# A change to a kernel

A Trainium2 kernel in raw Bass. Each change is traced through the code before it is run; then its result is given, and at the end why.

## The inputs

The reference program's inputs, by name, type and shape:

~~~text
x: float32 [64, 64, 128]
ctx_1024: float32 [64, 64, 128]
L0_attn_Wq: float32 [128, 64]
L0_attn_Wk: float32 [128, 16]
L0_attn_Wv: float32 [128, 32]
L0_attn_Wp: float32 [128, 128]
L0_attn_bp: float32 [128]
L0_xattn_igate_kernel: float32 [384, 8]
L0_xattn_igate_bias: float32 [8]
L0_xattn_fgate_kernel: float32 [384, 8]
L0_xattn_fgate_bias: float32 [8]
L0_xattn_outnorm_weight: float32 [8, 16]
L0_ffn_ternary_weight: int32 [128, 128]
L0_ffn_bias: float32 [128]
L0_ffn_act_scale: float32 []
L1_attn_Wqkv_w: float32 [384, 128]
L1_attn_Wqkv_b: float32 [384]
L1_attn_out_w: float32 [128, 128]
L1_attn_out_b: float32 [128]
L1_xattn_w_q: float32 [128, 128]
L1_xattn_b_q: float32 [128]
L1_xattn_w_k: float32 [128, 128]
L1_xattn_b_k: float32 [128]
L1_xattn_w_v: float32 [128, 128]
L1_xattn_b_v: float32 [128]
L1_xattn_w_o: float32 [128, 128]
L1_xattn_b_o: float32 [128]
L1_ffn_Wg: float32 [8, 128]
L1_ffn_W1: float32 [8, 341, 128]
L1_ffn_W2: float32 [8, 341, 128]
L1_ffn_W3: float32 [8, 128, 341]
~~~

## The kernel

This version passes the check below. Parts that the changes do not touch are left out, as marked.

~~~python
from contextlib import ExitStack
import concourse.bass as bass
from concourse import mybir
ALU = mybir.AluOpType
ACT = mybir.ActivationFunctionType
AX = mybir.AxisListType
F32 = mybir.dt.float32
BF16 = mybir.dt.bfloat16
U32 = mybir.dt.uint32
P = 128
SEQ = 64
TPC = 4
CW = TPC * P
NCH = 8
NT = NCH * TPC
# ... lines 16 to 26 left out
W_Q, W_CQ, W_K, W_CK, W_V, W_BV, W_O, W_BO, W_N = 0, 256, 512, 768, 896, 1024, 1152, 1408, 1536
# ... lines 28 to 35 left out
class Chain:
    def __init__(self, eng, sem):
        self.eng, self.sem, self.base, self.n = eng, sem, 0, 0
    def at(self, base):
        self.base, self.n = base, 0
    def link(self, ins):
        ins.then_inc(self.sem, 1)
        self.n += 1
        self.eng.wait_ge(self.sem, self.base + self.n)
def over_chunks(eng, chain, lens, prologue, body, epilogue=None):
    first, each = lens
    if chain:
        chain.at(0)
    prologue()
    body(0, 0, True)
    if chain:
        assert chain.n == first, (chain.n, first)
    with eng.Fori(0, (NCH - 2) // 2) as it:
        for u in range(2):
            if chain:
                chain.at(it * (2 * each) + (u * each + first))
            body(it * 2 + (1 + u), (1 + u) % 2, True)
            if chain:
                assert chain.n == each, (chain.n, each)
    if chain:
        chain.at((NCH - 2) * each + first)
    body(NCH - 1, (NCH - 1) % 2, False)
    if epilogue:
        epilogue()
def behind(c, u, i, lag, steps, what):
    k = i - lag
    if k >= 0:
# ... lines 68 to 73 stand in the diff
NP_ = len(MP)
MSLOT = {(0, 1): "x", (1, 0): "pre", (2, 0): "cum", (2, 1): "a", (3, 0): "v", (3, 1): "m"}
class Attn:
    def __init__(self, name, reps, scale, mask, kv_ctx, first):
        self.name, self.reps, self.scale, self.mask, self.kv_ctx, self.first = name, reps, scale, mask, kv_ctx, first
        self.steps = reps * TPC
        self.on_dve = ("k0", "k1", "v", "q0", "q1") if first else ("v",) if reps > 1 else ("v", "q1")
        self.phases = ["x"] + (["ctx"] if first else []) + ["k0", "k1", "v", "q0", "q1"]
        if reps > 1:
            self.slots = {(0, 1): "x", (1, 0): "k0", (2, 1): "out", (3, 0): "k1", (4, 0): "v", (5, 0): "q0", (6, 0): "q1"}
        else:
            self.slots = {(0, 1): "x", (1, 0): "k0", (1, 1): "k1", (2, 0): "v", (2, 1): "out", (3, 0): "q0", (3, 1): "q1"}
            if first:
                self.slots.update({(0, 0): "x", (0, 1): "ctx"})
        def order(prev, more):
            uses = []
            for i in range(self.steps):
                for at in (0, 1):
                    ph = self.slots.get((i, at))
                    if ph == "out" and prev or ph not in (None, "out") and more:
                        uses.append(ph)
            return uses
        self.orders = {"first": order(False, True), "mid": order(True, True), "last": order(True, False)}
    def base(self, c):
        n = len(self.phases)
# ... lines 99 to 101 left out
    def use(self, c, key):
        kind = "first" if is_first(c) else "last" if isinstance(c, int) and c == NCH - 1 else "mid"
        return self.base(c) + self.orders[kind].index(key)
    def prep(self, c, phase):
        if is_first(c):
            return self.phases.index(phase)
        return self.use(c - 1, phase)
    def tail(self):
        return self.base(NCH - 1) + len(self.orders["last"])
def decoder(nc, x_in, ctx_in, c32, c16, attn_w, ml_w, ffn_w, ffn_t, ffn_s, moe_g, moe_w1, moe_w2, moe_w3, out):
# ... lines 112 to 114 left out
    with ExitStack() as stack:
# ... lines 116 to 121 left out
        wts = [sb(f"wts{i}", [P, W_N]) for i in range(3)]
# ... lines 123 to 149 left out
        rstd = sb("rstd", [P, NT])
# ... lines 151 to 154 left out
        psX = stack.enter_context(nc.psum_tensor("psX", [P, CW], F32))
# ... lines 156 to 190 left out
        ctx_st = [vm[:, i, :, :, :].rearrange("p t j k -> p (t j k)")[:, 0:CW] for i in range(2)]
# ... lines 192 to 199 left out
        stages = [Attn("a0", 1, 0.5, 1, False, True),
                  Attn("a1", 3, 8 ** -0.5, 0, False, False),
                  Attn("a2", 1, 8 ** -0.5, None, True, False)]
        S = {}
        for st in stages:
            S[st.name] = {k: sem(f"{st.name}_{k}") for k in (
                "x_in0", "x_in1", "staged", "x_norm", "x_kept", "mix_full", "mix_free", "k_spread0", "k_spread1", "score", "shifted", "prob",
                "recip", "scaled", "turned", "turned_out", "ctx_full", "ctx_done", "stat", "rstd", "dve")}
        M = {k: sem(f"m_{k}") for k in (
            "x_norm", "x_kept", "mix_full", "mix_free", "k_spread0", "k_spread1", "gate_abs", "gate_exp", "gate_ln", "gate_lf",
            "score", "decay", "prod", "turned", "turned_out", "ctx_full", "ctx_done", "nm", "enm", "a_up", "cum_up",
            "pool", "summed", "stat", "rstd", "dve", "var")}
        F = {k: sem(f"f_{k}") for k in (
            "x_norm", "x_kept", "x_turned", "quant", "out", "taken", "stat", "rstd", "dve")}
        G = {k: sem(f"g_{k}") for k in (
            "x_norm", "x_kept", "x_turned", "x_up", "logit", "logit_up", "shift", "exp", "w_in", "h1", "sil", "h2", "hid",
            "out", "taken", "var", "rstd", "dve", "normed", "stored", "fin")}
# ... lines 217 to 220 left out
        def _(sp):
            for dst, src in ((cst, c32), (wts[0], attn_w[0]), (cmask, c16)):
                sp.dma_start(dst[:, :], src).then_inc(w_first, 16)
            raw = [vm[:, i, :, :, :].rearrange("p t j k -> p (t j k)")[:, 0:CW].rearrange("p (n d) -> p n d", n=TPC)
                   for i in range(2)]
            def keys(st, c, u):
                s = S[st.name]
                need(sp, s["score"], c * (2 * st.steps) - 2 * st.steps)
                sp.wait_ge(s["mix_free"], st.prep(c, "k1") + 1)
                for hh in range(8):
                    rows = slice(16 * hh, 16 * hh + 16)
                    sp.dma_start(kbd[u][rows, :, hh, :], kd[rows, u, :, :]).then_inc(s[f"k_spread{u}"], 16)
            def load(st, c, u):
                s = S[st.name]
                if not (isinstance(c, int) and c < 2):
                    sp.wait_ge(s["mix_full"], st.prep(c - 2, "ctx") + 1)
                    sp.wait_ge(s["x_kept"], c * 2 - 2)
                sp.dma_start(xs[:, u, :].rearrange("p (n d) -> p n d", n=TPC),
                             x_t[:, bass.ts(c, TPC), :]).then_inc(s[f"x_in{u}"], 16)
                sp.dma_start(raw[u], ctx_t[:, bass.ts(c, TPC), :]).then_inc(s[f"x_in{u}"], 16)
            st = stages[0]
            load(st, 0, 0)
            load(st, 1, 1)
            for dst, src in ((wts[1], attn_w[1]), (wts[2], attn_w[2]), (mlw, ml_w), (ffw, ffn_w), (fft, ffn_t), (mog, moe_g), (w3, moe_w3)):
                sp.dma_start(dst[:, :], src).then_inc(w_in, 16)
            sp.dma_start(scl[:, 0:1], ffn_s).then_inc(w_in, 16)
            sp.wait_ge(zeroed, ZEROED)
            keys(st, 0, 0)
            load(st, 2, 0)
            keys(st, 1, 1)
            load(st, 3, 1)
            keys(st, 2, 0)
            with sp.Fori(0, (NCH - 4) // 2) as it:
                for u in range(2):
                    load(st, it * 2 + (4 + u), u)
                    keys(st, it * 2 + (3 + u), 1 - u)
            keys(st, NCH - 1, 1)
            sp.wait_ge(S["a0"]["score"], 2 * stages[0].steps * NCH)
            def ml_keys(c, u):
                need(sp, M["score"], (c - 1) * TPC)
                for h in range(8):
                    rows = slice(16 * h, 16 * h + 16)
                    sp.dma_start(kbd[u][rows, 0, h, :], ctxT[rows, bass.ts(c, CW)]).then_inc(M[f"k_spread{u}"], 16)
# ... lines 264 to 272 stand in the diff
            sp.dma_start(w2v, moe_w2).then_inc(G["w_in"], 16)
            def store(c):
                sp.wait_ge(G["normed"], c + 1)
                sp.dma_start(out_t[:, bass.ts(c, TPC), :],
                             xres[:, bass.ts(c, TPC), :]).then_inc(G["stored"], 16)
            with sp.Fori(0, NCH) as c:
                store(c)
            sp.wait_ge(G["stored"], 16 * NCH)
        @block.gpsimd
        def _(g):
# ... lines 283 to 285 left out
            def rstd_of(c, stat, done):
                g.wait_ge(stat, c + 1)
                g.tensor_tensor(rstd[:, bass.ts(c, TPC)], mv[:, bass.ts(c, TPC), 1], cst[:, C_HALF:C_HALF + TPC],
                                ALU.pow).then_inc(done, 1)
            def keep(c, u, s, bias):
                g.wait_ge(s["x_norm"], c + 1)
                dst = xres[:, bass.ts(c, TPC), :]
                src = xs[:, u, :].rearrange("p (n d) -> p n d", n=TPC)
                if bias is None:
                    g.tensor_copy(dst, src).then_inc(s["x_kept"], 1)
                else:
                    g.tensor_tensor(dst, src, spread(bias.unsqueeze(1), [P, TPC, P]), ALU.add).then_inc(s["x_kept"], 1)
            def stage(c, u, dst, free, done):
                if free is not None:
                    g.wait_ge(*free)
                g.tensor_copy(dst[u], ctxT[:, bass.ts(c, CW)]).then_inc(done, 1)
            def later_operands():
                g.wait_ge(w_in, N_W)
                for i in (1, 2):
                    g.tensor_scalar(wts[i][:, W_K:W_V], wts[i][:, W_K:W_V], stages[i].scale, None, ALU.mult).then_inc(scaled, 1)
                g.tensor_tensor(mlw[:, 16:32], mlw[:, 16:32], mlw[:, 32:48], ALU.add).then_inc(scaled, 1)
                g.tensor_scalar(fftf[:, :], fft[:, :], -1.0, None, ALU.add).then_inc(tern_f, 1)
                g.wait_ge(S["a0"]["mix_full"], stages[0].prep(NCH - 1, "ctx") + 1)
                g.memset(vm[:, :, :, :, :], 0.0).then_inc(M["cum_up"], 1)
                g.wait_ge(M["cum_up"], 1)
# ... lines 311 to 326 stand in the diff
                                    spread(bias.unsqueeze(1), [P, TPC, P]), ALU.add).then_inc(s["x_kept"], 2)
                def divide(n, i):
                    g.wait_ge(s["recip"], n + 1)
                    for h in range(HALVES):
                        p = prob[i % 2][:, h * CW:(h + 1) * CW].rearrange("p (a k) -> p a k", a=8)
                        g.tensor_tensor(p, p, spread(recip[i % 2][:, 8 * h:8 * h + 8].unsqueeze(2), [P, 8, SEQ]),
                                        ALU.mult).then_inc(s["scaled"], 1)
                def body(c, u, more):
                    for i in range(st.steps):
                        behind(c, u, i, 1, st.steps, lambda n, uu, k: divide(n, k))
                        if i == 0 and more:
                            if st.first:
                                keep_first(c + 1, 1 - u)
                            else:
                                if st.kv_ctx:
                                    stage(c + 1, 1 - u, ctx_st, None if is_first(c) else (s["mix_full"], st.base(c)), s["staged"])
                                keep(c + 1, 1 - u, s, bias)
                        if i == 3 and not is_first(c):
                            rstd_of(c - 1, s["stat"], s["rstd"])
                    if st.first and not more:
# ... lines 347 to 352 stand in the diff
            chain = Chain(g, M["pool"])
            def ml_finish(c, u):
# ... lines 355 to 360 left out
                g.wait_ge(M["x_kept"], c + 1)
                g.tensor_tensor(xres[:, bass.ts(c, TPC), :], h3, xres[:, bass.ts(c, TPC), :], ALU.add).then_inc(M["summed"], 1)
                rstd_of(c, M["stat"], M["rstd"])
            def ml_body(c, u, more):
                if more:
                    stage(c + 1, 1 - u, kvst, None if is_first(c) else (M["mix_full"], (c + 1) * NP_), M["a_up"])
                    keep(c + 1, 1 - u, M, None)
                if not is_first(c):
                    ml_finish(c - 1, 1 - u)
            g.wait_ge(S["a0"]["mix_free"], stages[0].prep(NCH - 1, "ctx") + 1)
            for u in range(2):
                g.wait_ge(S["a0"][f"k_spread{u}"], 128 * NCH // 2)
            over_chunks(g, chain, (0, 3), lambda: [stage(0, 0, kvst, None, M["a_up"]), keep(0, 0, M, None)],
                        ml_body, lambda: ml_finish(NCH - 1, 1))
            def ff_body(c, u, more):
                if more:
# ... lines 377 to 385 stand in the diff
        @block.tensor
        def _(pe):
# ... lines 388 to 392 left out
            def values(src, wv):
                for t in range(TPC):
                    for h2 in range(2):
                        for b in range(2):
                            o = t * P + b * SEQ
# ... lines 398 to 404 stand in the diff
                    if ph == "x":
                        if st.first:
                            pe.wait_ge(s[f"x_in{u}"], of_parity(c, u, 32))
                        else:
                            pe.wait_ge(s["x_norm"], c + 1)
                        mm = turn_chunk(u, xs[:, u, :])
                    elif ph == "ctx":
                        mm = turn_chunk(u, ctx_st[u])
                    elif ph[0] in "kq":
                        if st.first and ph[0] == "k" and is_first(c):
                            pe.wait_ge(w_scaled, 1)
                        w = (W_K if ph[0] == "k" else W_Q) + P * int(ph[1])
                        src = ctxT[:, bass.ts(c, CW)] if st.kv_ctx and ph[0] == "k" else xT[:, u, :]
                        mm = pe.matmul(psX[:, :], wt[:, w:w + P], src, start=True, stop=True)
                    else:
                        if st.kv_ctx:
# ... lines 421 to 426 stand in the diff
                    if not (is_first(c) and i < 2):
                        pe.wait_ge(s["prob"], n - 1)
# ... lines 429 to 439 left out
                    for h in range(HALVES):
                        if i == 0:
                            pe.wait_ge(s["mix_free"], st.prep(c, f"q{h}") + 1)
# ... lines 443 to 447 left out
                        mm.then_inc(s["score"], 1)
# ... lines 449 to 455 left out
                def mix(n, u, i, c=None):
                    if i == 0:
                        pe.wait_ge(s["mix_free"], st.prep(c, "v") + 1)
# ... lines 459 to 467 left out
                def project(u, steps, use):
                    need(pe, s["mix_free"], use)
                    pe.wait_ge(s["ctx_done"], steps)
                    for t in range(TPC):
                        for h in range(HALVES):
                            mm = pe.matmul(psX[:, t * P:(t + 1) * P], q[:, u, h, t * P:(t + 1) * P],
                                           wt[:, W_O + h * P:W_O + (h + 1) * P], start=h == 0, stop=h == 1)
                    mm.then_inc(s["mix_full"], 1)
                def slot(c, u, i, at, more):
                    ph = st.slots.get((i, at))
                    if ph == "out" and not is_first(c):
                        project(1 - u, c * st.steps, st.use(c, "out"))
                    elif ph not in (None, "out") and more:
                        prepare(c + 1, 1 - u, ph)
                def body(c, u, more):
                    for i in range(st.steps):
                        score(c, u, i)
                        behind(c, u, i, 3, st.steps, lambda n, uu, k: mix(n, uu, k, c))
                        slot(c, u, i, 0, more)
                        behind(c, u, i, 2, st.steps, lambda n, uu, k: turn(n, k))
# ... lines 488 to 499 stand in the diff
                need(pe, M["mix_free"], n)
                if ph == "x":
                    pe.wait_ge(M["x_norm"], c + 1)
                    mm = turn_chunk(u, xs[:, u, :])
                elif ph == "v":
                    mm = values(kvst[u], cst[:, C_PV:C_PV + P])
                elif ph == "pre":
                    pe.wait_ge(M["a_up"], c + 1)
                    for t in range(TPC):
                        o = psX[:, t * 16:(t + 1) * 16]
                        pe.matmul(o, xT[:, u, t * P:(t + 1) * P], mlw[:, 0:16], start=True, stop=False)
                        mm = pe.matmul(o, kvst[u][:, t * P:(t + 1) * P], mlw[:, 16:32], start=False, stop=True)
                elif ph == "cum":
                    pe.wait_ge(M["gate_lf"], c + 1)
                    mm = pe.matmul(psX[:, 0:32], cst[:, C_CUM:C_CUM + P], lf.rearrange("p t g -> p (t g)"), start=True, stop=True)
                elif ph == "a":
                    mm = pe.transpose(psX[0:32, 0:P], agate, ident)
                else:
                    mm = pe.transpose(psX[:, 0:P], gT[:, P:2 * P], ident)
                mm.then_inc(M["mix_full"], 1)
            def ml_score(c, u, t):
# ... lines 521 to 523 left out
                if t == 0:
                    pe.wait_ge(M["mix_free"], (c + 1) * NP_ - 2)
# ... lines 526 to 540 left out
                if t == 0:
                    pe.wait_ge(M["mix_free"], (c + 1) * NP_)
                mm = pe.matmul(dec, ident, spread(negM[u][:, t, :].unsqueeze(2), [P, 8, SEQ]), start=False, stop=True,
                          skip_group_check=True)
                mm.then_inc(M["score"], 1)
# ... lines 546 to 558 left out
            def ml_body(c, u, more):
                for i in range(TPC):
                    ml_score(c, u, i)
                    behind(c, u, i, 1, TPC, lambda n, uu, k: ml_turn(n, k))
                    if more and (i, 0) in MSLOT:
                        ml_prepare(c + 1, 1 - u, MSLOT[i, 0])
                    behind(c, u, i, 2, TPC, ml_mix)
                    if more and (i, 1) in MSLOT:
                        ml_prepare(c + 1, 1 - u, MSLOT[i, 1])
# ... lines 568 to 573 left out
            over_chunks(pe, None, (0, 0), lambda: [ml_prepare(0, 0, ph) for ph in MP], ml_body, ml_epilogue)
            pe.wait_ge(tern_f, 1)
            pe.wait_ge(M["mix_free"], NCH * NP_)
            pe.transpose(psX[:, 0:P], fftf[:, :], ident).then_inc(tern_T, 1)
            def ff_turn(c, u):
                pe.wait_ge(F["x_norm"], c + 1)
                if not (isinstance(c, int) and c < 2):
                    pe.wait_ge(F["quant"], c - 1)
                for t in range(TPC):
                    mm = pe.transpose(psS[u][:, t * P:(t + 1) * P], xs[:, u, t * P:(t + 1) * P], ident)
                mm.then_inc(F["x_turned"], 1)
            def ff_body(c, u, more):
                pe.wait_ge(F["quant"], c + 1)
                need(pe, F["taken"], c)
                for t in range(TPC):
                    mm = pe.matmul(psV[:, t * P:(t + 1) * P], xT[:, u, t * P:(t + 1) * P], ffT[:, :], start=True, stop=True)
                mm.then_inc(F["out"], 1)
# ... lines 591 to 598 stand in the diff
                    pe.wait_ge(G["x_up"], (c - 1) * 2)
                for t in range(TPC):
                    mm = pe.transpose(psS[u][:, t * P:(t + 1) * P], xs[:, u, t * P:(t + 1) * P], ident)
                mm.then_inc(G["x_turned"], 1)
            def g_body(c, u, more):
                pe.wait_ge(G["x_up"], c * 2 + 1)
                need(pe, G["logit_up"], c)
                for t in range(TPC):
                    mm = pe.matmul(psX[:, t * NEXP:(t + 1) * NEXP], xT[:, u, t * P:(t + 1) * P], mog[:, :], start=True, stop=True)
# ... lines 608 to 614 stand in the diff
            def hidden(c, k, first):
                e, p = divmod(k, 3)
                n = c * NU + k
# ... lines 618 to 643 left out
            expert_chunk(0, True)
            with pe.Fori(1, NCH) as c:
                expert_chunk(c, False)
# ... lines 647 to 653 stand in the diff
                        return
                    act.wait_ge(s["mix_full"], st.prep(c, ph) + 1)
                    if ph == "x":
                        ins = act.copy(xT[:, u, :], psX[:, :])
                    elif ph == "ctx":
                        ins = act.copy(ctxT[:, bass.ts(c, CW)], psX[:, :])
                    elif ph[0] == "k":
                        h = int(ph[1])
                        if h == 0 and not (isinstance(c, int) and c < 2):
                            act.wait_ge(s[f"k_spread{u}"], of_parity(c - 2, u, 128))
                        o = W_CK + h * SEQ
                        ins = act.activation(kd[:, u, h, :], psX[:, :], ACT.Identity, bias=wt[:, o:o + 1])
                    else:
                        h = int(ph[1])
                        for b in range(2):
                            o = W_CQ + (h * 2 + b) * SEQ
                            ins = act.activation(
                                q[:, u, h, :].rearrange("p (t b k) -> p t b k", t=TPC, b=2)[:, :, b, :],
# ... lines 672 to 677 stand in the diff
                    if not (is_first(c) and i < 2):
                        act.wait_ge(s["turned"], n - 1)
                    act.activation(prob[i % 2], psS[i % 2][:, :], ACT.Exp).then_inc(s["prob"], 1)
# ... lines 681 to 694 left out
                def slot(c, u, i, at, more):
                    ph = st.slots.get((i, at))
                    if more and ph not in (None, "out"):
                        prepare(c + 1, 1 - u, ph)
                def body(c, u, more):
                    for i in range(st.steps):
                        behind(c, u, i, 3, st.steps, context)
                        slot(c, u, i, 0, more)
                        behind(c, u, i, 2, st.steps, lambda n, uu, k: turned(n, k, is_first(c) and k < 2))
                        exps(c, i)
# ... lines 705 to 715 stand in the diff
                n = c * NP_ + MP.index(ph)
                if ph == "x":
                    act.wait_ge(M["mix_full"], n + 1)
                    act.copy(xT[:, u, :], psX[:, :]).then_inc(M["mix_free"], 1)
                elif ph == "pre":
                    act.wait_ge(M["gate_abs"], c + 1)
                    act.activation(flog, fabs, ACT.Exp).then_inc(M["gate_exp"], 1)
                    act.wait_ge(M["gate_exp"], c + 1)
                    act.activation(flog, flog, ACT.Ln, bias=1.0).then_inc(M["gate_ln"], 1)
                elif ph == "m":
                    act.wait_ge(M["nm"], c + 1)
                    act.activation(enm[u], enm[u], ACT.Exp).then_inc(M["enm"], TPC)
# ... lines 728 to 732 left out
            def ml_decay(c, t):
                n = c * TPC + t
                act.wait_ge(M["score"], n + 1)
# ... lines 736 to 738 left out
            def ml_body(c, u, more):
                for i in range(TPC):
                    ml_decay(c, i)
                    behind(c, u, i, 1, TPC, lambda n, uu, k: ml_turned(n, k, is_first(c) and k < 2))
                    for ph in (("x",), ("pre",), (), ("m",))[i]:
                        if more:
# ... lines 745 to 752 stand in the diff
                act.copy(ctxT[:, bass.ts(c, CW)], psS[u][:, 0:CW]).then_inc(G["x_up"], 1)
            g_body(0, 0)
            with act.Fori(0, 3) as it:
                for u in range(2):
                    g_body(it * 2 + (1 + u), (1 + u) % 2)
            g_body(NCH - 1, 1)
# ... lines 759 to 773 left out
        def _(dve):
            dve.memset(kbd[0][:, :, :, :], 0.0).then_inc(zeroed, 1)
            dve.wait_ge(w_first, 48)
            dve.tensor_scalar(wts[0][:, W_K:W_V], wts[0][:, W_K:W_V], stages[0].scale, None, ALU.mult).then_inc(w_scaled, 1)
            dve.wait_ge(zeroed, ZEROED)
            def normalise(c, u, s, prev):
                dve.wait_ge(prev, c + 1)
                if not (isinstance(c, int) and c < 2):
                    dve.wait_ge(s["x_kept"], c - 1)
                for t in range(TPC):
                    n = c * TPC + t
                    ins = dve.tensor_scalar(xs[:, u, t * P:(t + 1) * P], xres[:, n, :], mv[:, n, 0:1],
                                            rstd[:, bass.ts(n, 1)], ALU.subtract, ALU.mult)
                ins.then_inc(s["x_norm"], 1)
# ... lines 788 to 798 left out
            def values_out(u, wv, s):
                src = psX[:, :].rearrange("p (t b j d) -> p t b j d", t=TPC, b=2, j=8)
                for h2 in range(2):
                    rows = slice(h2 * SEQ, (h2 + 1) * SEQ)
                    for b in range(2):
                        o = h2 * 16 + b * 8
                        bv = wv[rows, h2 * SEQ:(h2 + 1) * SEQ].rearrange("p (j d) -> p j d", j=8)
# ... lines 806 to 814 stand in the diff
                    if ph not in st.on_dve:
                        return
                    dve.wait_ge(s["mix_full"], st.prep(c, ph) + 1)
                    if ph[0] == "k":
                        h = int(ph[1])
                        if h == 0 and not (isinstance(c, int) and c < 2):
                            dve.wait_ge(s[f"k_spread{u}"], of_parity(c - 2, u, 128))
                        ck = wt[:, W_CK + h * SEQ:W_CK + (h + 1) * SEQ]
                        dve.tensor_tensor(kd[:, u, h, :].rearrange("p (b k) -> p b k", b=8),
                                          psX[:, :].rearrange("p (b k) -> p b k", b=8),
                                          spread(ck.unsqueeze(1), [P, 8, SEQ]), ALU.add).then_inc(s["mix_free"], 1)
                    elif ph[0] == "q":
                        h = int(ph[1])
                        for b in range(2):
                            o = W_CQ + (h * 2 + b) * SEQ
                            cq = wt[:, o:o + SEQ]
                            ins = dve.scalar_tensor_tensor(
                                q[:, u, h, :].rearrange("p (t b k) -> p t b k", t=TPC, b=2)[:, :, b, :],
                                psX[:, :].rearrange("p (t b k) -> p t b k", t=TPC, b=2)[:, :, b, :],
                                cst[:, C_MB + b:C_MB + b + 1], spread(cq.unsqueeze(1), [P, TPC, SEQ]), ALU.mult, ALU.add)
# ... lines 835 to 840 stand in the diff
                        dve.wait_ge(s["score"], c * (2 * st.steps) + (2 * i + h + 1))
                        ins = dve.tensor_reduce(rmax[i % 2][:, 8 * h:8 * h + 8], sc[:, 8 * h:8 * h + 8, :], AX.X, ALU.max)
# ... lines 843 to 849 left out
                def residual(c, use):
                    dve.wait_ge(s["x_kept"], c * 2 + 2 if st.first else c + 1)
                    dve.wait_ge(s["mix_full"], use + 1)
                    dve.tensor_tensor(xres[:, bass.ts(c, TPC), :], psX[:, :].rearrange("p (n d) -> p n d", n=TPC),
                                      xres[:, bass.ts(c, TPC), :], ALU.add).then_inc(s["mix_free"], 1)
                    dve.wait_ge(s["mix_free"], use + 1)
                    moments(chain, c, s["stat"])
                def slot(c, u, i, at, more):
# ... lines 858 to 860 left out
                    elif ph not in (None, "out") and more:
                        prepare(c + 1, 1 - u, ph)
                def body(c, u, more):
                    for i in range(st.steps):
                        if i == 0 and more:
                            prepare(c + 1, 1 - u, "norm")
                        shift(c, i)
                        slot(c, u, i, 0, more)
# ... lines 869 to 878 stand in the diff
                n = c * NP_ + MP.index(ph) if ph in MP else None
                if ph == "norm":
                    normalise(c, u, M, S["a0"]["rstd"])
# ... lines 882 to 884 left out
                if ph in ("norm", "lf", "x"):
                    return
                dve.wait_ge(M["mix_full"], n + 1)
                if ph == "v":
# ... lines 889 to 894 left out
                    ins.then_inc(M["mix_free"], 1)
                elif ph == "pre":
                    dve.tensor_tensor(pre, psX[:, 0:64].rearrange("p (t g) -> p t g", t=TPC),
                                      spread(mlw[:, 48:64].unsqueeze(1), [P, TPC, 16]), ALU.add).then_inc(M["mix_free"], 1)
                    dve.wait_ge(M["mix_free"], n + 1)
                    dve.scalar_tensor_tensor(fabs, pre[:, :, 8:16], -1.0, pre[:, :, 8:16], ALU.mult, ALU.min).then_inc(M["gate_abs"], 1)
                elif ph == "cum":
                    chain.link(dve.tensor_copy(cum, psX[:, 0:32]))
                    dve.tensor_tensor(agate.rearrange("p (t g) -> p t g", t=TPC), pre[:, :, 0:8],
                                      cum.rearrange("p (t g) -> p t g", t=TPC), ALU.subtract).then_inc(M["mix_free"], 1)
                elif ph == "a":
# ... lines 906 to 909 left out
                    dve.tensor_tensor(abd[0:32, u, :, :, :], spread(a4, [32, 2, 8, SEQ]), spread(d4, [32, 2, 8, SEQ]),
                                      ALU.mult).then_inc(M["mix_free"], 1)
                else:
                    dve.tensor_scalar(negM[u], psX[:, 0:32].rearrange("p (t g) -> p t g", t=TPC), -1.0, None,
                                      ALU.mult).then_inc(M["mix_free"], 1)
                    dve.wait_ge(M["mix_free"], n + 1)
# ... lines 916 to 946 left out
            def ml_moments(c):
                dve.wait_ge(M["summed"], c + 1)
# ... lines 949 to 960 stand in the diff
                        ml_prepare(c + 1, 1 - u, MSLOT[i, 1])
                    behind(c, u, i, 2, TPC, ml_ctx)
                    if more and i < 3 and (i, 1) in MSLOT:
                        ml_prepare(c + 1, 1 - u, MSLOT[i, 1])
                    if more and i == 1:
                        ml_prepare(c + 1, 1 - u, "lf")
# ... lines 967 to 970 left out
            def ff_weights():
                dve.wait_ge(w_in, N_W)
                scale, finite = Chain(dve, scl_done), scl[:, 3:4]
# ... lines 974 to 990 left out
            over_chunks(dve, chain, (3 + 3 + 8, 3 + 16 + 5 + 2),
                        lambda: [ml_prepare(0, 0, ph) for ph in ("norm", "x", "pre", "lf", "cum", "a", "v", "m")],
                        ml_body, ml_epilogue)
            chain = Chain(dve, F["dve"])
            def ff_quantise(c, u):
                dve.wait_ge(F["x_turned"], c + 1)
                qn = tmp[:, u, :]
                chain.link(dve.tensor_scalar(qn, psS[u][:, 0:CW], scl[:, 2:3], ROUND, ALU.mult, ALU.add))
                chain.link(dve.tensor_scalar(qn, qn, -ROUND, 127.0, ALU.add, ALU.min))
                dve.tensor_scalar(xT[:, u, :], qn, -127.0, scl[:, 1:2], ALU.max, ALU.mult).then_inc(F["quant"], 1)
# ... lines 1001 to 1006 stand in the diff
                                  xres[:, bass.ts(c, TPC), :], ALU.add).then_inc(F["taken"], 1)
                dve.wait_ge(F["taken"], c + 1)
                moments(chain, c, F["stat"])
# ... lines 1010 to 1018 stand in the diff
                    dve.wait_ge(G["x_turned"], c - 1)
                    dve.wait_ge(G["x_kept"], c - 1)
                for t in range(TPC):
                    n = c * TPC + t
# ... lines 1023 to 1028 stand in the diff
            def g_body(c, u, more):
                if more:
                    g_norm(c + 1, 1 - u)
# ... lines 1032 to 1038 stand in the diff
            dve.tensor_tensor(gate[:, :, :], gl, each(gm), ALU.subtract).then_inc(G["shift"], 1)
            chain.link(dve.tensor_tensor(g1, g1, iota, ALU.mult))
            chain.link(dve.tensor_reduce(gn, g1, AX.X, ALU.max))
# ... lines 1042 to 1055 left out
            fin = Chain(dve, G["fin"])
            def take(c, e, first):
                dve.wait_ge(G["out"], c * NEXP + e + 1)
                if first and e == 0:
                    dve.wait_ge(G["x_kept"], NCH)
# ... lines 1061 to 1071 left out
            def out_norm(c):
                dve.wait_ge(G["rstd"], c + 1)
                for t in range(TPC):
                    n = c * TPC + t
                    ins = dve.tensor_scalar(xres[:, n, :], xres[:, n, :], mv[:, n, 0:1], rstd[:, bass.ts(n, 1)],
# ... lines 1077 to 1102 left out
def kernel(**inputs):
# ... lines 1104 to 1114 left out
    def blob(wq, bq, wk, bk, wv, bv, wo, bo):
# ... lines 1116 to 1127 left out
        b[:, W_BO:W_BO + P] = np.broadcast_to(bo, (P, P))
# ... lines 1129 to 1200 left out
~~~

## The check

Each version is built for the chip and then run in the instruction-level simulator with its race detector on. The run must end, and the outputs must be finite and agree with the reference within bounds. A version can fail by a data race, a semaphore race, a deadlock, NaN or inf, wrong values, a read of memory that it has not written, or a refusal by the build. The simulator fills memory that was never written with NaN and refuses most reads of bytes that still belong to an earlier tile.

## Change 1, to the kernel above

~~~diff
--- before.py
+++ after.py
@@ -68,6 +68,10 @@
         what(c * steps + k, u, k)
     elif not is_first(c):
         what(c * steps + k, 1 - u, k + steps)
+def before_next(prepare, *phases):
+    if prepare:
+        for ph in phases:
+            prepare(0, 0, ph)
 def is_first(c):
     return isinstance(c, int) and c == 0
 MP = ["x", "pre", "cum", "a", "v", "m"]
@@ -264,9 +268,11 @@
             sp.wait_ge(S["a0"]["mix_free"], stages[0].prep(NCH - 1, "ctx") + 1)
             over_chunks(sp, None, (0, 0), lambda: ml_keys(0, 0),
                         lambda c, u, more: ml_keys(c + 1, 1 - u) if more else None)
-            for st, before, n in ((stages[1], M["score"], NCH * TPC), (stages[2], S["a1"]["score"], 2 * stages[1].steps * NCH)):
-                sp.wait_ge(before, n)
-                over_chunks(sp, None, (0, 0), lambda: keys(st, 0, 0),
+            for st, before, n in ((stages[1], M["score"], TPC), (stages[2], S["a1"]["score"], 2 * stages[1].steps)):
+                sp.wait_ge(before, n * (NCH - 1))
+                keys(st, 0, 0)
+                sp.wait_ge(before, n * NCH)
+                over_chunks(sp, None, (0, 0), lambda: None,
                             lambda c, u, more: keys(st, c + 1, 1 - u) if more else None)
             sp.wait_ge(S["a2"]["score"], 2 * stages[2].steps * NCH)
             sp.dma_start(w1v, moe_w1).then_inc(G["w_in"], 16)
@@ -311,16 +317,16 @@
                 for h2 in range(2):
                     g.memset(vm[h2 * SEQ:(h2 + 1) * SEQ, :, :, :, 64 + h2], 1.0).then_inc(M["cum_up"], 1)
                 g.wait_ge(M["cum_up"], 3)
-            def attention(st, wt):
+            def attn_start(st, wt):
+                if st.kv_ctx:
+                    stage(0, 0, ctx_st, None, S[st.name]["staged"])
+                keep(0, 0, S[st.name], wt[:, W_BO:W_BO + P])
+            def attention(st, wt, start_next=None):
                 s = S[st.name]
                 bias = wt[:, W_BO:W_BO + P]
                 def prologue():
                     if st.first:
                         keep_first(0, 0)
-                    else:
-                        if st.kv_ctx:
-                            stage(0, 0, ctx_st, None, s["staged"])
-                        keep(0, 0, s, bias)
                 def keep_first(c, u):
                     g.wait_ge(s[f"x_in{u}"], of_parity(c, u, 32))
                     g.tensor_tensor(xres[:, bass.ts(c, TPC), :], xs[:, u, :].rearrange("p (n d) -> p n d", n=TPC),
@@ -347,6 +353,8 @@
                         later_operands()
                 def epilogue():
                     divide(NCH * st.steps - 1, st.steps - 1)
+                    if start_next:
+                        start_next()
                     rstd_of(NCH - 1, s["stat"], s["rstd"])
                 over_chunks(g, None, (0, 0), prologue, body, epilogue)
             attention(stages[0], wts[0])
@@ -377,9 +385,10 @@
                     keep(c + 1, 1 - u, F, ffw[:, 0:P])
                 rstd_of(c, F["stat"], F["rstd"])
             over_chunks(g, None, (0, 0), lambda: keep(0, 0, F, ffw[:, 0:P]), ff_body)
-            attention(stages[1], wts[1])
-            attention(stages[2], wts[2])
-            over_chunks(g, None, (0, 0), lambda: keep(0, 0, G, None),
+            attn_start(stages[1], wts[1])
+            attention(stages[1], wts[1], lambda: attn_start(stages[2], wts[2]))
+            attention(stages[2], wts[2], lambda: keep(0, 0, G, None))
+            over_chunks(g, None, (0, 0), lambda: None,
                         lambda c, u, more: keep(c + 1, 1 - u, G, None) if more else None)
             with g.Fori(0, NCH) as c:
                 rstd_of(c, G["var"], G["rstd"])
@@ -398,7 +407,7 @@
                             mm = pe.matmul(psX[h2 * SEQ:(h2 + 1) * SEQ, o:o + SEQ], src[:, o:o + SEQ],
                                            wv[:, h2 * SEQ:(h2 + 1) * SEQ], start=True, stop=True)
                 return mm
-            def attention(st, wt):
+            def preparer(st, wt):
                 s = S[st.name]
                 def prepare(c, u, ph):
                     need(pe, s["mix_free"], st.prep(c, ph))
@@ -421,6 +430,10 @@
                             pe.wait_ge(s["staged"], c + 1)
                         mm = values(ctx_st[u] if st.kv_ctx else xT[:, u, :], wt[:, W_V:W_V + P])
                     mm.then_inc(s["mix_full"], 1)
+                return prepare
+            def attention(st, wt, begun=False, nxt=None):
+                s, prepare = S[st.name], preparer(st, wt)
+                ready = preparer(nxt, wts[stages.index(nxt)]) if nxt else None
                 def score(c, u, i):
                     n = c * st.steps + i
                     r, t = divmod(i, TPC)
@@ -488,12 +501,22 @@
                         slot(c, u, i, 1, more)
                 def epilogue():
                     u, n = (NCH - 1) % 2, NCH * st.steps
+                    if nxt:
+                        pe.wait_ge(s["mix_free"], st.tail())
+                    before_next(ready, "x")
                     mix(n - 3, u, st.steps - 3)
+                    before_next(ready, "k0")
                     for d in (2, 1):
                         turn(n - d, st.steps - d)
                         mix(n - d, u, st.steps - d)
+                        before_next(ready, "k1" if d == 2 else "v")
+                    if nxt:
+                        pe.wait_ge(S[nxt.name]["mix_free"], 4)
                     project(u, n, st.tail())
-                over_chunks(pe, None, (0, 0), lambda: [prepare(0, 0, ph) for ph in st.phases], body, epilogue)
+                    if nxt:
+                        pe.wait_ge(s["mix_free"], st.tail() + 1)
+                    before_next(ready, "q0", "q1")
+                over_chunks(pe, None, (0, 0), lambda: [prepare(0, 0, ph) for ph in st.phases if not begun], body, epilogue)
             attention(stages[0], wts[0])
             def ml_prepare(c, u, ph):
                 n = c * NP_ + MP.index(ph)
@@ -591,8 +614,8 @@
                 if more:
                     ff_turn(c + 1, 1 - u)
             over_chunks(pe, None, (0, 0), lambda: ff_turn(0, 0), ff_body)
-            attention(stages[1], wts[1])
-            attention(stages[2], wts[2])
+            attention(stages[1], wts[1], nxt=stages[2])
+            attention(stages[2], wts[2], begun=True)
             def g_turn(c, u):
                 pe.wait_ge(G["x_norm"], c + 1)
                 if not (isinstance(c, int) and c < 2):
@@ -608,7 +631,9 @@
                 mm.then_inc(G["logit"], 1)
                 if more:
                     g_turn(c + 1, 1 - u)
-            over_chunks(pe, None, (0, 0), lambda: g_turn(0, 0), g_body)
+            g_turn(0, 0)
+            pe.wait_ge(S["a2"]["mix_free"], stages[2].tail() + 1)
+            over_chunks(pe, None, (0, 0), lambda: None, g_body)
             NU = NEXP * 3
             pe.wait_ge(G["w_in"], 32)
             pe.wait_ge(G["x_up"], 2 * NCH)
@@ -647,7 +672,7 @@
             down(NCH - 1, NEXP - 1, False)
         @block.scalar
         def _(act):
-            def attention(st, wt):
+            def preparer(st, wt):
                 s = S[st.name]
                 def prepare(c, u, ph):
                     if ph in st.on_dve:
@@ -672,6 +697,10 @@
                                 psX[:, :].rearrange("p (t b k) -> p t b k", t=TPC, b=2)[:, :, b, :],
                                 ACT.Identity, bias=wt[:, o:o + 1], scale=cst[:, C_MB + b:C_MB + b + 1])
                     ins.then_inc(s["mix_free"], 1)
+                return prepare
+            def attention(st, wt, begun=False, nxt=None):
+                s, prepare = S[st.name], preparer(st, wt)
+                ready = preparer(nxt, wts[stages.index(nxt)]) if nxt else None
                 def exps(c, i):
                     n = c * st.steps + i
                     act.wait_ge(s["shifted"], n + 1)
@@ -705,11 +734,15 @@
                         slot(c, u, i, 1, more)
                 def epilogue():
                     u, n = (NCH - 1) % 2, NCH * st.steps
+                    before_next(ready, "x")
                     context(n - 3, u, st.steps - 3)
+                    before_next(ready, "k0")
                     for d in (2, 1):
                         turned(n - d, st.steps - d, False)
                         context(n - d, u, st.steps - d)
-                over_chunks(act, None, (0, 0), lambda: [prepare(0, 0, ph) for ph in st.phases], body, epilogue)
+                        before_next(ready, "k1" if d == 2 else "v")
+                    before_next(ready, "q0", "q1")
+                over_chunks(act, None, (0, 0), lambda: [prepare(0, 0, ph) for ph in st.phases if not begun], body, epilogue)
             act.wait_ge(zeroed, ZEROED)
             attention(stages[0], wts[0])
             def ml_prepare(c, u, ph):
@@ -745,8 +778,8 @@
                             ml_prepare(c + 1, 1 - u, ph)
             over_chunks(act, None, (0, 0), lambda: [ml_prepare(0, 0, ph) for ph in MP], ml_body,
                         lambda: ml_turned(NCH * TPC - 1, 3, False))
-            attention(stages[1], wts[1])
-            attention(stages[2], wts[2])
+            attention(stages[1], wts[1], nxt=stages[2])
+            attention(stages[2], wts[2], begun=True)
             def g_body(c, u):
                 act.wait_ge(G["x_turned"], c + 1)
                 act.copy(xT[:, u, :], psS[u][:, 0:CW]).then_inc(G["x_up"], 1)
@@ -806,9 +839,8 @@
                         ins = dve.tensor_tensor(vbd[rows, u, :, :, o:o + 8], src[rows, :, b, :, :],
                                                 spread(bv.unsqueeze(1), [SEQ, TPC, 8, DH]), ALU.add)
                 ins.then_inc(s["mix_free"], 1)
-            def attention(st, wt, prev):
+            def preparer(st, wt, prev):
                 s = S[st.name]
-                chain = Chain(dve, s["dve"])
                 def prepare(c, u, ph):
                     if ph == "norm" and not st.first:
                         normalise(c, u, s, prev)
@@ -835,6 +867,10 @@
                         ins.then_inc(s["mix_free"], 1)
                     else:
                         values_out(u, wt[:, W_BV:W_BV + P], s)
+                return prepare
+            def attention(st, wt, prev, begun=(), nxt=None, norm_next=None):
+                s, prepare = S[st.name], preparer(st, wt, prev)
+                chain = Chain(dve, s["dve"])
                 def shift(c, i):
                     sc = psS[i % 2][:, :].rearrange("p (h k) -> p h k", h=16)
                     for h in range(HALVES):
@@ -869,10 +905,14 @@
                         behind(c, u, i, 1, st.steps, lambda n, uu, k: total(n, k))
                         slot(c, u, i, 1, more)
                 def epilogue():
+                    if norm_next:
+                        norm_next()
                     total(NCH * st.steps - 1, st.steps - 1)
+                    before_next(nxt, "v")
                     residual(NCH - 1, st.tail())
+                    before_next(nxt, "q1")
                 over_chunks(dve, chain, (2 * st.steps - 1, 2 * st.steps + 2),
-                            lambda: [prepare(0, 0, ph) for ph in ["norm"] + st.phases], body, epilogue)
+                            lambda: [prepare(0, 0, ph) for ph in ["norm"] + st.phases if ph not in begun], body, epilogue)
             attention(stages[0], wts[0], None)
             chain = Chain(dve, M["dve"])
             def ml_prepare(c, u, ph):
@@ -949,12 +989,12 @@
                 moments(chain, c, M["stat"])
             def ml_body(c, u, more):
                 for i in range(TPC):
-                    if more and i == 0:
-                        ml_prepare(c + 1, 1 - u, "norm")
                     n = c * TPC + i
                     dve.wait_ge(M["decay"], n + 1)
                     dve.scalar_tensor_tensor(prob[i % 2][:, 0:CW], psS[i % 2][:, 0:CW], 0.25, prob[i % 2][:, 0:CW],
                                              ALU.mult, ALU.mult).then_inc(M["prod"], 1)
+                    if more and i == 0:
+                        ml_prepare(c + 1, 1 - u, "norm")
                     if more and (i, 0) in MSLOT:
                         ml_prepare(c + 1, 1 - u, MSLOT[i, 0])
                     if more and i == 3:
@@ -1001,6 +1041,9 @@
             def ff_body(c, u, more):
                 if more:
                     normalise(c + 1, 1 - u, F, M["rstd"])
+                else:
+                    dve.wait_ge(F["x_kept"], NCH - 1)
+                    normalise(0, 0, S["a1"], F["rstd"])
                 dve.wait_ge(F["x_kept"], c + 1)
                 dve.wait_ge(F["out"], c + 1)
                 dve.tensor_tensor(xres[:, bass.ts(c, TPC), :], psV[:, :].rearrange("p (n d) -> p n d", n=TPC),
@@ -1010,9 +1053,6 @@
                 if more:
                     ff_quantise(c + 1, 1 - u)
             over_chunks(dve, chain, (2 + 2 + 2, 2 + 2), lambda: [normalise(0, 0, F, M["rstd"]), ff_quantise(0, 0)], ff_body)
-            attention(stages[1], wts[1], F["rstd"])
-            attention(stages[2], wts[2], S["a1"]["rstd"])
-            chain = Chain(dve, G["dve"])
             def g_norm(c, u):
                 dve.wait_ge(S["a2"]["rstd"], c + 1)
                 if not (isinstance(c, int) and c < 2):
@@ -1023,6 +1063,10 @@
                     ins = dve.tensor_scalar(xs[:, u, t * P:(t + 1) * P], xres[:, n, :], mv[:, n, 0:1],
                                             rstd[:, bass.ts(n, 1)], ALU.subtract, ALU.mult)
                 ins.then_inc(G["x_norm"], 1)
+            cross = preparer(stages[2], wts[2], S["a1"]["rstd"])
+            attention(stages[1], wts[1], F["rstd"], begun=("norm",), nxt=cross, norm_next=lambda: cross(0, 0, "norm"))
+            attention(stages[2], wts[2], S["a1"]["rstd"], begun=["norm"] + stages[2].phases, norm_next=lambda: g_norm(0, 0))
+            chain = Chain(dve, G["dve"])
             iota = spread(cst[:, C_IOTA:C_IOTA + 8].unsqueeze(1), [P, NT, NEXP])
             def each(a):
                 return spread(a.unsqueeze(2), [P, NT, NEXP])
@@ -1032,7 +1076,7 @@
                 dve.wait_ge(G["logit"], c + 1)
                 dve.tensor_copy(gl[:, bass.ts(c, TPC), :], psX[:, 0:32].rearrange("p (t g) -> p t g", t=TPC))\
                    .then_inc(G["logit_up"], 1)
-            over_chunks(dve, None, (0, 0), lambda: g_norm(0, 0), g_body)
+            over_chunks(dve, None, (0, 0), lambda: None, g_body)
             dve.wait_ge(G["logit_up"], NCH)
             chain.link(dve.tensor_reduce(gm, gl, AX.X, ALU.max))
             chain.link(dve.tensor_tensor(g1, gl, each(gm), ALU.is_equal))
~~~

### Trace

1. Hunks in order.
 - Helper `before_next` added.
 - SP: `keys(st, 0, 0)` for a1/a2 now follows `before >= n*7`; the rest follow `n*8`. Touches kbd[0] and k_spread0.
 - GpSimd: `attn_start` (stage and keep of chunk 0) is split out. It runs before a1, in a1's epilogue for a2, and a2's epilogue does `keep(0, 0, G, None)`. Touches xres chunk 0 and ctx_st[0] in vm.
 - PE: `preparer`; a1's epilogue interleaves a2's x, k0, k1, v, q0, q1 through psX. `g_turn(0,0)` moves ahead of a new a2 mix_free wait.
 - ACT: same split, with x, k0, k1, q0 in its epilogue.
 - DVE: norm_next, v and q1 in the epilogue; ML norm moved after the first product; a1's norm moved into the last `ff_body`; g_norm(0,0) moved into a2's epilogue.

2. Counts. a1 has orders first = 6, mid = 7, last = 1 ("out" only). Six prologue phases, then 6 for chunk 0 and 7 for each of chunks 1..6, give base(7) = 6+6+42 = 54 and tail = 55. The lines of `base` are partly left out, but this count is forced by the emitted phases. a2 has prep(0, x..q1) = 0..5.

3. ML norm move. Can DVE starve itself? The product for (c,0) waits `M["decay"]`, which needs ACT, which needs `M["score"]`. Printed lines of `ml_score(c,0)` want mix_free (c+1)*NP_, supplied in chunk c-1's body. GpSimd's `keep(c+1)` is delayed, and `ml_finish(c-1)` after it, but the product needs neither. The middle trip c=3 reads the same way. `normalise` makes no chain link, so the asserts 14 and 26 hold. No cycle.

4. Last `ff_body`, c=7. `dve.wait_ge(F["x_kept"], NCH - 1)` is 7, so keep(6) has finished with xs slot 0. PE's turn of chunk 6 was covered by `dve.wait_ge(F["x_turned"], c + 1)` in quantise(6). The read of rstd chunk 0 is covered by F["rstd"] >= 1. GpSimd provides x_kept 7 in body(5) without needing this instruction. a1 x_norm becomes 1.

5. What starts early from that? PE issues a1's x only after the FF matmuls of chunk 7, into psX; FF products go to psV, which DVE may still be reading. ACT copies into xT slot 0 after mix_full 1; matmuls of FF chunk 6 precede it on PE, whose matmuls complete in program order. a1's k0/k1 go to kd slot 0. v waits for DVE, which comes after its psV read. PE's first score uses psS[0], whose quantise(6) was awaited by PE. Does the moments scratch alias kd or q? Those allocations are left out; no printed line shows overlap.

6. GpSimd `attn_start(stages[1])` follows `rstd_of(7, F)`, then waits x_norm >= 1, so DVE's read of xres chunk 0 precedes the overwrite. For normalise(1), xs slot 1: DVE waited F x_kept >= 8 in the last FF trip.

7. SP for a1. M score >= 28 covers ML chunks 0..6, so kbd[0] has no remaining reader; chunk 7 reads kbd[1]. keys also waits a1 mix_free >= 3, so kd slot 0 is filled. For a2, 24*7 = 168 covers a1 chunks 0..6, and a2 mix_free >= 3 follows. Chunk 1 goes to kbd[1] only after 192. Both slots are safe.

8. a1 epilogue, DVE `cross(0,0,"norm")`. With c=0 there is no x_kept wait inside. Is xs slot 0 still read by a1's keep(6)? `residual(6)` ran in body(7)'s out slot with `dve.wait_ge(s["x_kept"], ... c + 1)` = 7, which closes it; its mix_full wait covers PE's turn. a1 rstd >= 1 has long been met.

9. PE epilogue by hand. Wait a1 mix_free 55: residual(6) has left psX. x needs a2 x_norm 1, given by DVE ahead of total(95). ACT takes x first (mix_free 1), then context(93). PE does mix(93), then k0; ACT answers context(93), k0 (2). d=2: turn, mix(94), k1; ACT turned, context(94), k1 (3). d=1: turn(95) needs divide(95), which needs recip from DVE's total(95); DVE reached that without waiting for PE's v. GpSimd divides, then stages ctx_st[0], raising staged to 1. PE mix(95), then v after mix_free 3 and staged 1. Orders match on each engine; no circle.

10. DVE takes v at a2 mix_full 4 and raises mix_free to 4. PE waits 4 before `project(u, n, st.tail())`, because project itself only checks a1's semaphore. mix_full a1 = 56, residual(7) raises mix_free to 56, PE waits 56, then q0 (ACT, 5) and q1 (DVE, 6). ACT returns on v and q1 through `if ph in st.on_dve`. psX always has one holder.

11. Slots written early: xT[0], kd[0], q[0], vbd[0]. a1 chunk 7 lives in slot 1. kd[0] was read by the chunk 6 spread DMA, and the left-out part of `score` holds its k_spread wait; SP's own counter line for k0 tests only c >= 2. Had it been absent the earlier scores would be unordered too, yet that line is not visible. q[0] was read by project(6), earlier on PE. vbd[0] was read by mixes of chunk 6, also earlier.

12. Does ctx_st[0] in vm collide with a1's attention? a1 values go to vbd, and `later_operands` memsets vm while a0 is using vbd, so the two differ. vm's ML readers finished before a1.

13. GpSimd keep for a2 waits a2 x_norm 1 before overwriting xres chunk 0; DVE's residual(7) touches chunk 7. It precedes `rstd_of(7)`, but x_norm came first on DVE, so no loop. a2's normalise(1) in xs[1]: residual(7) waited x_kept 8.

14. a2 to MoE. g_norm(0,0) writes xs[0]; residual(6) of a2 waited x_kept 7. `g_turn(0,0)` writes psS[0] after PE's last turns, whose probabilities had already been exponentiated. The logits go to psX: is a2's residual(7) finished? `pe.wait_ge(S["a2"]["mix_free"], stages[2].tail() + 1)` closes it. g_norm(1) follows residual(7), so xs[1] is free. DVE chain asserts are reached before epilogues, and prepare links nothing.

15. No new operand form, no space growth. The riskiest access is psX shared between a1's projection and a2's phases, closed by the waits for 55, a2's 4, and 56. The residual risk is in aliases and waits among the left-out lines. The forecast is that the version passes.

Verdict before the run: it passes the check (chance of passing: 83 in 100).

### Result

The version passed the check.

## Why change 1 passed

A near version failed with a data race:

~~~text
PsumBankConflict: PSUM bank conflict (core 0): PE WRITE(psX) and the earlier DVE READ(psX) both use PSUM bank 7, partitions 0-31, and nothing orders them: the earlier instruction is DVE instruction #2011 and engine PE is only synchronized with DVE instructions through #2010.
Prior Instruction I-10864 : DVE TensorTensor wait:S[a2_mix_full]>=56 out=[dt.float32@xres_set+3584:[[4096, 128], [1, 512]]] in=[dt.float32@psX_set:[[512, 128], [1, 512]], dt.float32@xres_set+3584:[[4096, 128], [1, 512]]] op=AluOpType.add  update:S[a2_mix_free]++1
[cut]
~~~

From that version to this one:

~~~diff
--- before.py
+++ after.py
@@ -632,5 +632,7 @@
                 if more:
                     g_turn(c + 1, 1 - u)
-            over_chunks(pe, None, (0, 0), lambda: g_turn(0, 0), g_body)
+            g_turn(0, 0)
+            pe.wait_ge(S["a2"]["mix_free"], stages[2].tail() + 1)
+            over_chunks(pe, None, (0, 0), lambda: None, g_body)
             NU = NEXP * 3
             pe.wait_ge(G["w_in"], 32)
~~~

The weakest place is psX where a2 hands over to the MoE router. a2's last projection lands in psX and DVE reads it in `residual(NCH - 1, st.tail())`. PE then overwrites psX with the router logits. Earlier, `g_norm(0, 0)` followed that residual on DVE, so PE's chain through `G["x_norm"]` and `G["x_up"]` implied psX was free. With `norm_next=lambda: g_norm(0, 0)` the norm comes before the residual. The first router trip then waits only for `G["x_up"]` >= 1, since its `logit_up` bound is 0.

The near version lacked a wait there. Its message names the earlier access: a DVE TensorTensor waiting `a2_mix_full` >= 56 and reading psX, with PE synchronised only through #2010 while the read is #2011. The PE write is likely the first logit matmul, as its instruction is not printed.

The added `pe.wait_ge(S["a2"]["mix_free"], stages[2].tail() + 1)` closes it. tail is 6 + 6 + 6·7 + 1 = 55, so the wait is for 56, the increment that this very residual makes. `g_turn(0, 0)` may stay ahead of it because it writes psS. The deciding rule, that a PE write and a DVE read of one bank must be ordered, is in the message and in the Trainium skill's PSUM page. A simulator pass proves nothing about the chip.

The trace in hindsight. The forecast was right. Step 14 decided it: it asked whether a2's `residual(7)` had finished before the logits reach psX and quoted the wait that closes it.

Step 11 has one false phrase, "SP's own counter line for k0 tests only c >= 2": the printed test guards `act.wait_ge(s[f"k_spread{u}"], ...)` in ACT's prepare, not a wait on SP. The counts 54, 55, 56, 168, 192, 14 and 26 recompute correctly.

Step 11 also rested on a left-out wait in `score`. Steps 5 and 12 rested on unprinted allocations, step 12 inferring that vm and vbd differ. The pass shows no fault from these in the simulator.

To carry over. When a normalisation is moved ahead of the residual that reads a shared PSUM bank, check whether its semaphore also told TensorE that the bank was free, and look for an explicit wait on the residual's own increment before the next write.
